# A change to a kernel

A Trainium2 kernel in raw Bass. Each change is traced through the code before it is run; then its result is given, and at the end why.

## The inputs

From the reference program:

~~~python
kernel_name = 'mk_vit_tower_d1_tok_img2048_r4_ff6c5d'
~~~

The reference program's inputs, by name, type and shape:

~~~text
x: float32 [16, 192, 64, 2]
L0_tok_log_dt: float32 [192]
L0_tok_B_ri: float32 [192, 64, 2]
L0_tok_inv_A_real: float32 [192, 64]
L0_tok_A_imag: float32 [192, 64]
L0_attn_Wq: float32 [512, 512]
L0_attn_Wk: float32 [512, 512]
L0_attn_Wv: float32 [512, 1024]
L0_attn_Wg: float32 [512, 1024]
L0_attn_Wo: float32 [1024, 512]
L0_attn_g_norm_weight: float32 [128]
L0_ffn_W_gate: float32 [16, 512]
L0_ffn_W_qkv: float32 [1536, 512]
~~~

## The kernel

This version passes the check below. Parts that the changes do not touch are left out, as marked.

~~~python
from contextlib import ExitStack
from dataclasses import dataclass
import numpy as np
import concourse.bass as bass
from concourse import mybir
F32 = mybir.dt.float32
F32R = mybir.dt.float32r
BF16 = mybir.dt.bfloat16
ALU = mybir.AluOpType
ACT = mybir.ActivationFunctionType
AX = mybir.AxisListType.X
P = 128
BATCH, T, D = 16, 192, 512
NS = 64
PAIRS = BATCH // 2
TP = 2 * T
NT = TP // P
KC = D // P
EPS = 1e-5
UNITS = 4
HCH = 16
# ... lines 22 to 25 left out
NL = NB0 + NB1 + NA
# ... lines 27 to 32 left out
FH, FD = 16, 32
# ... lines 34 to 41 left out
    def __init__(self, sem, per, step=1):
        self.sem, self.per, self.step = sem, per, step
    def prime(self, eng):
        eng.sem_inc(self.sem, self.per * self.step + 1)
    def at(self, i, k):
        return i * (self.per * self.step) + ((self.per + k) * self.step + 1)
# ... lines 48 to 71 left out
def stage_p(nc, sem, sb, psum, ident, d):
# ... lines 73 to 91 left out
    turn = sb("turn", [P, 2, HCH, NL])
# ... lines 93 to 173 left out
    PB = [4, 5, 6, 7]
    WQ, WK, WV, WG = 0, 1, 2, 4
# ... lines 176 to 256 left out
    def scalar(act):
# ... lines 258 to 260 left out
        nc.scalar.activation(ex, prm[:, 0:2, :], ACT.Exp).then_inc(par_act, 1)
# ... lines 262 to 270 left out
        def angle_size(c):
            q = c[1] % 2
            act.wait_ge(reduced.sem, chunk_at(reduced, c, 1))
            nc.scalar.activation(turn[:, q], ang[:, q], ACT.Abs).then_inc(trig_step.sem, 1)
        def sines(c):
# ... lines 276 to 280 left out
            nc.scalar.activation(cs[:, q], turn[:, q], ACT.Sin, scale=-1.0, bias=half_pi)
            if c == (0, 0):
                half_angles()
        def decay_exp(c):
            q = c[1] % 2
            act.wait_ge(decayed.sem, chunk_at(decayed, c, 1))
            nc.scalar.activation(mag[:, q], mag[:, q], ACT.Exp).then_inc(trig.sem, 1)
# ... lines 288 to 322 left out
        def v_evac(u, f):
# ... lines 324 to 326 left out
            bank = PB[(6 * u[1] + 2 + f) % 4]
            nc.scalar.activation(vs[:, f], psum[:, bank, :], ACT.Copy).then_inc(v_out.sem, 1)
        def g_tanh(u, f):
# ... lines 330 to 332 left out
            bank = PB[(6 * u[1] + 4 + f) % 4]
            nc.scalar.activation(gs[:, f], psum[:, bank, :], ACT.Tanh, scale=0.5).then_inc(tanh.sem, 1)
# ... lines 335 to 383 left out
    def vector(dve):
# ... lines 385 to 391 left out
        V = nc.vector
# ... lines 393 to 402 left out
        def reduce(c):
# ... lines 404 to 411 left out
            chain.then(V.tensor_scalar(turn[:, q], ang[:, q], INV_2PI, ROUND, ALU.mult, ALU.add))
            chain.then(V.tensor_scalar(turn[:, q], turn[:, q], ROUND, None, ALU.subtract))
            f2 = lambda x: x.rearrange("p h l -> p (h l)")
            chain.then(V.scalar_tensor_tensor(f2(ang[:, q]), f2(turn[:, q]), -C1, f2(ang[:, q]), ALU.mult, ALU.add))
            chain.then(V.scalar_tensor_tensor(f2(ang[:, q]), f2(turn[:, q]), -C2, f2(ang[:, q]), ALU.mult, ALU.add))
            chain.then(V.scalar_tensor_tensor(f2(ang[:, q]), f2(turn[:, q]), -C3, f2(ang[:, q]), ALU.mult, ALU.add))
# ... lines 418 to 493 left out
        def rope(u, n):
            dve.wait_ge(qk_sum.sem, qk_sum.of(u, n + 1))
            dve.wait_ge(rope_rows.sem, rope_rows.of(step_of(u, -1), n + 1))
            bank = PB[(6 * u[1] + n) % 4]
            tab = rope_t[:, bass.ds(u[0] * UNITS + u[1], 1), :].rearrange("p o f -> p (o f)")
            x = psum[:, bank, :].rearrange("p (h s f) -> p h s f", h=RH, s=2)
            b = rt[:, n, 1].rearrange("p (h s f) -> p h s f", h=RH, s=2)
            V.tensor_tensor(rt[:, n, 0].rearrange("p (x f) -> p x f", f=32),
                            psum[:, bank, :].rearrange("p (x f) -> p x f", f=32),
# ... lines 503 to 505 left out
        def gates(u, f):
            dve.wait_ge(tanh.sem, tanh.of(u, f + 1))
            bank = PB[(6 * u[1] + 4 + f) % 4]
            V.scalar_tensor_tensor(gs[:, f], gs[:, f], 1.0, psum[:, bank, :], ALU.add, ALU.mult).then_inc(gated.sem, 1)
# ... lines 510 to 563 left out
    def gpsimd(pool):
# ... lines 565 to 579 left out
        def moving(u):
# ... lines 581 to 588 left out
            elif f == 0:
# ... lines 590 to 641 left out
    def tensor(pe):
# ... lines 643 to 677 left out
        def slot(u):
# ... lines 679 to 685 left out
            elif valid(nxt):
# ... lines 687 to 694 left out
            if valid(u):
                pe.wait_ge(gated.sem, gated.of(prev, 1))
                project(u, WV, 2).then_inc(v_sum.sem, 1)
                pe.wait_ge(gated.sem, gated.of(prev, 2))
                project(u, WV + 1, 3).then_inc(v_sum.sem, 1)
# ... lines 700 to 706 left out
        def first():
# ... lines 708 to 716 left out
            project(u, WV, 2).then_inc(v_sum.sem, 1)
            project(u, WV + 1, 3).then_inc(v_sum.sem, 1)
# ... lines 719 to 742 left out
def stage_q(nc, sem, sb, psum, ident, d, units):
# ... lines 744 to 796 left out
    SB = [0, 1]
# ... lines 798 to 849 left out
    def sync(sp, f):
# ... lines 851 to 862 left out
        def slot(i, back, ahead):
            if ahead:
# ... lines 865 to 875 left out
            if ahead:
# ... lines 877 to 909 left out
    def scalar(act, f):
# ... lines 911 to 942 left out
        def slot(i, back, ahead):
            if i == 0:
                act.wait_ge(const_in, 32)
            if ahead:
# ... lines 947 to 955 left out
            for t in range(1, NT):
                o_squares(i, 2 * t)
                if ahead:
# ... lines 959 to 962 left out
                if ahead:
# ... lines 964 to 987 left out
    def vector(dve, f):
        for s in (s_mask, y_ready, y_low, residual):
            s.prime(dve)
        V = nc.vector
        dve.wait_ge(const_in, 32)
        def masked(i, h):
            dve.wait_ge(s_sum.sem, s_sum.at(i, h // 2 + 1))
            dve.wait_ge(pv_sum.sem, pv_sum.at(i, h - 1))
            for c, kt in ((slice(0, 2 * T), 0), (slice(2 * T, SW), 2)):
                last = V.scalar_tensor_tensor(st[:, h % 2, c], psum[:, SB[h % 2], c], gk[:, kt, h:h + 1], mask[:, c],
# ... lines 998 to 1023 left out
        def slot(i, back, ahead):
# ... lines 1025 to 1035 left out
            for m in range(1, HG):
# ... lines 1037 to 1045 left out
                elif m > 1:
# ... lines 1047 to 1051 left out
                if not ahead and m == 1:
# ... lines 1053 to 1094 left out
    def tensor(pe, f):
# ... lines 1096 to 1104 left out
        def scores(i, m):
# ... lines 1106 to 1111 left out
            for kt, (to, qs) in enumerate(KEYS):
                for odd in range(2):
                    rows_h = slice(RK * odd, RK * odd + RK)
                    last = nc.tensor.matmul(psum[:, SB[odd], to], kT[rows_h, i % 2, m, cols(kt)],
                                            qT[rows_h, i % 2, m, qs], start=True, stop=True)
            last.then_inc(s_sum.sem, 1)
        def values(i, h):
            pe.wait_ge(s_mask.sem, s_mask.at(i, h + 1))
            if h == 0:
                pe.wait_ge(v_in[i % 2].sem, v_in[i % 2].at(i // 2, 1))
            pe.wait_ge(y_ready.sem, y_ready.at(i, h - 2 if h >= 2 else h - 1))
            if (i, h) == (0, 1):
                units["v_evacuated"](pe, 1)
            if (i, h) == (0, 2):
                units["gated"](pe, 0)
            hv = slice(h * RV, (h + 1) * RV)
            o = lambda t: psum[:, OB[h % 3], t * RV:(t + 1) * RV]
            vt = lambda t: v[i % 2][:, t, hv]
            s = lambda a, b: st[:, h % 2, a:b]
            nc.tensor.matmul(o(0), s(0, P), vt(0), start=True, stop=True)
            nc.tensor.matmul(o(1), s(2 * T - P, 2 * T), vt(1), start=True, stop=True)
            nc.tensor.matmul(o(2), s(2 * T, SW), vt(2), start=True, stop=False, skip_group_check=True)
            nc.tensor.matmul(o(2)[0:R], s(P, T), vt(0), start=False, stop=False, skip_group_check=True)
            last = nc.tensor.matmul(o(2)[R:P], s(T, T + R), vt(1), start=False, stop=True, skip_group_check=True)
            last.then_inc(pv_sum.sem, 1)
# ... lines 1137 to 1158 left out
        def slot(i, back, ahead):
            scores(i, 0)
            if ahead:
# ... lines 1162 to 1169 left out
            values(i, 0)
            scores(i, 1)
            if back:
                if ahead:
# ... lines 1174 to 1177 left out
            values(i, 1)
            if back:
                if ahead:
# ... lines 1181 to 1186 left out
            for m in range(1, 3):
                if back:
                    wo(i - 1, m - 1, 0)
                values(i, 2 * m)
                scores(i, m + 1)
                if ahead:
# ... lines 1193 to 1198 left out
                values(i, 2 * m + 1)
                if ahead:
# ... lines 1201 to 1206 left out
            values(i, 6)
            if ahead:
# ... lines 1209 to 1214 left out
            values(i, 7)
            if ahead:
# ... lines 1217 to 1265 left out
def stage_f(nc, sem, sb, psum, ident, d, ended):
# ... lines 1267 to 1269 left out
    HB = 4
    QW = TP + R
    FULL = 2 * FH // HB
    NS_F = FULL + FH // 2
# ... lines 1274 to 1276 left out
    qs_odd = sb("q_stack_odd", [P, FH, QW], F32R)
    yn = sb("y_normed", [P, 2, FH, FD])
# ... lines 1279 to 1282 left out
    sel = sb("picked_rows", [P, 2, NT, FH, FD])
    pr = sb("probs", [P, 2, 512])
    lg_first = sb("v_spread_odd", [P, TP])
    vr_odd = lg_first[:, 0:NB * FD]
    qs_even = sb("q_stack_even", [P, FH, QW], F32R)
# ... lines 1288 to 1298 left out
    lg = sb("logits", [P, 5, NT, FH])
    sm = sb("gate_small", [P, 4, 4])[:, :, 0:NT]
    mx = sb("row_max", [P, 4, HB])
    dsum = sb("den_sums", [P, NT, FH])
    den = sb("den", [P, FH])
# ... lines 1304 to 1306 left out
    yT = sb("y_heads_t", [P, FH // HB, P])
# ... lines 1308 to 1313 left out
    gw = sb("wgate_split", [P, KC, 2, FH], F32R)
    gw_raw = sb("wgate_raw", [P, KC, FH])
    desc = sb("desc", [P, FH])
    maskb = sb("mask_f", [P, P + R], BF16)
    identb = sb("ident_b", [P, P], BF16)
# ... lines 1319 to 1325 left out
    const_in = sem("const_in_f")
    gw_split = sem("gate_weight_split")
    w_in = [sem(f"wf_in{q}") for q in range(NW)]
    w_high = sem("wf_high_ready")
    w_low = sem("wf_low_ready")
    half_ready = sem("half_ready_f")
    h_in = [Signal(sem(f"h2_in{q}"), 1, 48) for q in range(NH)]
    mean_var = Signal(sem("mean_var_f"), 1)
    pool_s = Signal(sem("pool_chain_scales"), 3)
    pool_k = Signal(sem("pool_chain_k"), 3)
    pool_v = Signal(sem("pool_chain_v"), 4)
    rstd = Signal(sem("rstd_ready_f"), 1)
    normed = Signal(sem("x2_rows"), NT)
    x_sum = Signal(sem("x2_transposed"), NT)
    x_high = Signal(sem("x2_high_ready"), NT)
    x_low = Signal(sem("x2_low_ready"), NT)
    lgt_sum = Signal(sem("logits_t_summed"), 1)
    lgt_out = Signal(sem("logits_t_evacuated"), 1)
    lg_sum = Signal(sem("logits_summed"), 1)
    dve_f = Signal(sem("dve_chain_f"), 7)
    dve_g = Signal(sem("dve_chain_gate"), 2)
    lg_read = Signal(sem("logits_read"), 1)
    lg_less = Signal(sem("logits_less_max"), 1)
    lg_exp = Signal(sem("logits_exp"), 1)
    gate_inv = Signal(sem("gate_inverted"), 1)
    q_sum = Signal(sem("q_t_summed"), KC)
    q_high = Signal(sem("q_t_high_ready"), KC)
    q_low = Signal(sem("q_t_low_ready"), KC)
    q_stacked = Signal(sem("q_stacked"), 1, 16 * 16)
    k_sum = Signal(sem("k_summed_f"), NT)
    v_sum = Signal(sem("v_summed_f"), NT)
    k_picked = Signal(sem("k_picked"), NT)
    v_picked = Signal(sem("v_picked"), NT)
    k_ready = Signal(sem("k_shared_ready"), 1)
    v_ready = Signal(sem("v_shared_ready"), 1)
    v_stored = Signal(sem("v_shared_stored"), 1, 16)
    v_spread = Signal(sem("v_shared_spread"), 1, 48)
    k_stacked = Signal(sem("k_stacked"), 1)
    kt_sum = Signal(sem("k_stack_transposed"), 1)
    kt_out = Signal(sem("k_stack_evacuated"), 1)
    s_sum = Signal(sem("scores_summed_f"), NS_F)
    s_max = Signal(sem("scores_max_negative"), NS_F)
    probs = Signal(sem("probs_ready"), NS_F)
    p_turned = Signal(sem("probs_turned"), NS_F)
    y_sum = Signal(sem("y_summed"), NV)
    yt_out = Signal(sem("y_heads_evacuated"), NT)
    yr_sum = Signal(sem("y_rows_transposed"), NT)
    inv = Signal(sem("denominator_inverted"), NT)
    y_norm = Signal(sem("y_normed"), NT)
    added = Signal(sem("y_added"), NT)
# ... lines 1376 to 1384 stand in the diff
    def lg_bank(i):
        return 7 if i else 5
    def q_bank(i, c):
        return (6, 7 if i else 4, 6, 7)[c]
    def k_bank(i, t):
        return (7 if i else 0, 6, 7)[t]
    def v_bank(i, t):
        return (6, 6 if i else 0, 6)[t]
    def cols(t):
        return slice((0, 2 * P, P)[t], (0, 2 * P, P)[t] + P)
# ... lines 1395 to 1400 stand in the diff
        return range(HB * (n % 4), HB * (n % 4) + HB) if n < FULL else range(2 * (n - FULL), 2 * (n - FULL) + 2)
    def keys_of(n):
        return P if n < FULL else T
    def place_of(n):
        if n == FULL - 1:
            return turned_even, 0
        if n < FULL:
            return (turned_even, 512 * n) if n < 4 else (turned_odd, 512 * (n - 4))
        return (turned_even, 512 + T * 2 * (n - FULL)) if n < FULL + 4 else (turned_odd, T * 2 * (n - FULL - 4))
    def slot_of(n):
        m, at = place_of(n)
        return m[:, at:at + len(heads_of(n)) * keys_of(n)]
    def four_heads(n, a, b):
        m, at = place_of(n)
        w = keys_of(n)
        rows = slice(a * B, (a + 1) * B)
        if n < FULL:
            return m[rows, at:at + HB * w].rearrange("p (h n) -> p h n", h=HB)[:, :, b * B:(b + 1) * B]
        k = b * B
        return m[rows, at:at + HB * w].rearrange("p (s k n) -> p s k n", s=2, n=R)[:, :, k // R:k // R + (5 if b < 4 else 2):4 if b < 4 else 1,
                                                                                   k % R:k % R + B]
    def freed(g):
        i, n = divmod(g, NS_F)
        return y_sum.at(i - 1, 3) if n < 4 else y_sum.at(i, (0, 1, 2)[(n >= 7) + (n >= 12)])
    def steps(step):
        for i in range(PAIRS):
            for n in range(NS_F):
                step(i, n, i > 0, i + 1 < PAIRS, i + 2 < PAIRS)
    def sync(sp):
        for s in (*h_in, *stored, q_stacked, v_stored, v_spread):
            s.prime(sp)
        h2 = d["h2"].rearrange("(b t) f -> t b f", t=T)
        out = d["out"].rearrange("(b t) f -> t b f", t=T)
        def load_h(i):
            if i >= NH:
                sp.wait_ge(stored[i % NH].sem, stored[i % NH].at(i // NH - 1, 1))
            s, h = h_in[i % NH], hin[:, i % NH]
            sp.dma_start(h[:, 0:2], h2[0:P, 2 * i:2 * i + 2]).then_inc(s.sem, 16)
            sp.dma_start(h[0:R, 2], h2[P:T, 2 * i]).then_inc(s.sem, 16)
            sp.dma_start(h[R:P, 2], h2[P:T, 2 * i + 1]).then_inc(s.sem, 16)
        def store(i, t):
            sp.wait_ge(added.sem, added.at(i, t + 1))
            s, h = stored[i % NH], hin[:, i % NH, t]
            if t < 2:
                sp.dma_start(out[0:P, 2 * i + t], h).then_inc(s.sem, 16)
            else:
                sp.dma_start(out[P:T, 2 * i], h[0:R]).then_inc(s.sem, 16)
                sp.dma_start(out[P:T, 2 * i + 1], h[R:P]).then_inc(s.sem, 16)
        def q_stack(i):
            sp.wait_ge(q_low.sem, q_low.at(i, KC))
# ... lines 1451 to 1453 left out
            for s in range(4):
                src = (q_high_rows, q_high_rows, q_low_rows, q_low_rows)[s]
                for h in range(4):
                    sp.dma_start(qsT[i % 2][s * FD:(s + 1) * FD, h:FH:4].bitcast(F32),
# ... lines 1458 to 1468 left out
        def constants():
# ... lines 1470 to 1472 left out
            sp.dma_start(identb[:, :], d["ident_b"]).then_inc(const_in, 16)
# ... lines 1474 to 1485 left out
                    if i + 3 == PAIRS - 1:
                        ended["stored"](sp)
                    if i + 3 < PAIRS:
                        load_h(i + 3)
                if i + 1 < PAIRS:
                    q_stack(i + 1)
                store(i, 0)
                store(i, 1)
                if i + 1 < PAIRS:
                    spread_v(i + 1)
            store(PAIRS - 1, 2)
            for i in range(PAIRS - NH, PAIRS):
                sp.wait_ge(stored[i % NH].sem, stored[i % NH].at(i // NH, 1))
        return {"constants": constants, "weight": weight, "rows": load_h, "run": run}
    def scalar(act):
        for s in (normed, x_high, lgt_out, lg_exp, q_high, kt_out, probs, yt_out):
            s.prime(act)
        def norm(i, t):
            act.wait_ge(rstd.sem, rstd.at(i, 1))
            act.wait_ge(x_sum.sem, x_sum.at(i, t - 1 if t >= 2 else 0))
            nc.scalar.activation(x2[:, t % 2], hin[:, i % NH, t], ACT.Identity, scale=rs[:, 2, t:t + 1],
                                 bias=rs[:, 3, t:t + 1]).then_inc(normed.sem, 1)
        def x_split(i, t):
            act.wait_ge(x_sum.sem, x_sum.at(i, t + 1))
            act.wait_ge(v_sum.sem, v_sum.at(i - 1, t + 1))
            nc.scalar.activation(xhi[:, :, cols(t)],
                                 psum[:, xt_bank(i, t), :].rearrange("p (k n) -> p k n", k=KC),
                                 ACT.Copy).then_inc(x_high.sem, 1)
        def logits_evac(i):
            act.wait_ge(lgt_sum.sem, lgt_sum.at(i, 1))
            act.wait_ge(lg_sum.sem, lg_sum.at(i - 1, 1))
            nc.scalar.activation(logits_t(i), psum[0:2 * FH, lg_bank(i), 0:TP], ACT.Copy).then_inc(lgt_out.sem, 1)
        def logits_exp(i):
            act.wait_ge(lg_less.sem, lg_less.at(i, 1))
            nc.scalar.activation(lg[:, 4], lg[:, 1], ACT.Exp).then_inc(lg_exp.sem, 1)
        def q_split(i, c):
            act.wait_ge(q_sum.sem, q_sum.at(i, c + 1))
            act.wait_ge(q_stacked.sem, q_stacked.at(i, 0))
            nc.scalar.activation(qhi[c], psum[:, q_bank(i, c), 0:TP].rearrange("p (b n) -> p b n", b=2), ACT.Copy,
                                 scale=SCALE_F).then_inc(q_high.sem, 1)
        def kt_evac(i):
            act.wait_ge(kt_sum.sem, kt_sum.at(i, 1))
            act.wait_ge(s_sum.sem, s_sum.at(i - 1, 0))
            both = psum[:, KTB, 0:TP].rearrange("p (b n) -> p b n", b=2)
            nc.scalar.activation(ksT[:, i % 2, :, 0:T], both, ACT.Copy)
            nc.scalar.activation(ksT[:, i % 2, :, T:T + P], both[:, :, 0:P], ACT.Copy).then_inc(kt_out.sem, 1)
        def exps(g):
            i, n = divmod(g, NS_F)
            t, heads, w = tile_of(n), heads_of(n), keys_of(n)
            act.wait_ge(s_max.sem, s_max.at(0, g + 1))
            act.wait_ge(p_turned.sem, p_turned.at(0, g - 1))
# ... lines 1537 to 1543 stand in the diff
            act.wait_ge(y_sum.sem, y_sum.at(i, t + 1 if t < 2 else NV))
            act.wait_ge(yr_sum.sem, yr_sum.at(i, t))
            nc.scalar.activation(yT[:, :, :].rearrange("p j (a n) -> p a j n", a=4),
                                 psum[:, YB[0]:YB[3] + 1, 0:P].rearrange("p a (j n) -> p a j n", j=HB), ACT.Copy
                                 ).then_inc(yt_out.sem, 1)
        def step(i, n, back, ahead, beyond):
            g = NS_F * i + n
            if n == 0 and ahead:
                logits_evac(i + 1)
            if g + 1 < LAST:
                exps(g + 1)
            if ahead:
                if n < KC:
                    q_split(i + 1, n)
                if n == 1:
                    logits_exp(i + 1)
                if n == 12:
                    kt_evac(i + 1)
            if beyond:
                if n in (9, 10):
                    norm(i + 2, n - 9)
                if n in (11, 13, 14):
                    x_split(i + 2, n // 2 - 5 if n < 14 else 2)
                if n == 12:
# ... lines 1568 to 1574 stand in the diff
            nc.scalar.activation(gw[:, :, 0], gw_raw[:, :, :], ACT.Copy).then_inc(gw_split, 1)
        def weight(n):
            act.wait_ge(w_in[n], 16)
            if n == 1:
                ended["weights_split"](act)
            nc.scalar.activation(w_hi[ORDER[n]][:, :, :], raw[:, :, :], ACT.Copy).then_inc(w_high, 1)
        def run():
            logits_exp(0)
            q_split(0, 0)
            q_split(0, 1)
            weight(2)
            q_split(0, 2)
            q_split(0, 3)
            norm(1, 0)
            norm(1, 1)
            x_split(1, 0)
            norm(1, 2)
            x_split(1, 1)
            kt_evac(0)
            x_split(1, 2)
            ended["stored"](act)
            exps(0)
            steps(step)
            y_evac(PAIRS - 1, 2)
        return {"gate_weight": gate_weight, "weight": weight, "norm": norm, "x_split": x_split, "logits_evac": logits_evac,
                "run": run}
    def vector(dve):
        for s in (mean_var, x_low, dve_f, dve_g, lg_read, lg_less, gate_inv, q_low, k_picked, v_picked, k_stacked,
                  s_max, p_turned, inv, y_norm):
            s.prime(dve)
        V = nc.vector
        flat = lambda x: x.rearrange("p k n -> p (k n)")
        def gate_weight():
            dve.wait_ge(gw_split, 1)
            V.tensor_tensor(gw[:, :, 1], gw_raw[:, :, :], gw[:, :, 0].bitcast(F32), ALU.subtract).then_inc(gw_split, 1)
        def weight(n, part):
            dve.wait_ge(w_high, n + 1)
            k = slice(part * KC // 2, (part + 1) * KC // 2)
            V.tensor_tensor(flat(w_lo[ORDER[n]][:, k]), flat(raw[:, k]), flat(w_hi[ORDER[n]][:, k].bitcast(F32)),
                            ALU.subtract).then_inc(w_low, 1)
        def row_stats(i):
            dve.wait_ge(h_in[i % NH].sem, h_in[i % NH].at(i // NH, 1))
            dve.wait_ge(rstd.sem, rstd.at(i - 1, 1))
            for t in range(NT):
                V.bn_stats(stats[:, t], hin[:, i % NH, t])
            dve.drain()
            for t in range(NT):
                last = V.bn_aggr(mv[:, t], stats[:, t])
            last.then_inc(mean_var.sem, 1)
        def x_split(i, t):
            dve.wait_ge(x_high.sem, x_high.at(i, t + 1))
            V.tensor_tensor(xlo[:, :, cols(t)], psum[:, xt_bank(i, t), :].rearrange("p (k n) -> p k n", k=KC),
                            xhi[:, :, cols(t)].bitcast(F32), ALU.subtract).then_inc(x_low.sem, 1)
        def choose(i):
            c = Chain(dve, dve_f, i)
            dve.wait_ge(lg_sum.sem, lg_sum.at(i, 1))
            both = psum[:, lg_bank(i), TP:TP + NT * 2 * FH].rearrange("p (t s f) -> p t s f", t=NT, s=2)
            c.then(V.tensor_copy(lg[:, 3], both[:, :, 0]))
            V.tensor_tensor(lg[:, 0], lg[:, 3], both[:, :, 1], ALU.add).then_inc(lg_read.sem, 1)
            dve.wait_ge(lg_read.sem, lg_read.at(i, 1))
            c.then(V.reduce_max(sm[:, 0], lg[:, 0], AX))
            V.tensor_tensor(lg[:, 1], lg[:, 0], bcast(sm[:, 0], 2, FH), ALU.subtract).then_inc(lg_less.sem, 1)
            dve.wait_ge(lg_less.sem, lg_less.at(i, 1))
            c.then(V.tensor_scalar(lg[:, 2], lg[:, 1], 0.0, None, ALU.is_equal))
            c.then(V.tensor_tensor(lg[:, 2], lg[:, 2], bcast(desc[:, :], 1, NT), ALU.mult))
            c.then(V.reduce_max(sm[:, 1], lg[:, 2], AX))
            c.then(V.tensor_tensor(lg[:, 2], lg[:, 2], bcast(sm[:, 1], 2, FH), ALU.subtract))
            c.then(V.tensor_scalar(lg[:, 3], lg[:, 2], 0.0, None, ALU.is_equal))
            c.done()
        def gate(i):
            c = Chain(dve, dve_g, i)
            dve.wait_ge(lg_exp.sem, lg_exp.at(i, 1))
            c.then(V.reduce_sum(sm[:, 2], lg[:, 4], AX))
            dve.wait_ge(v_ready.sem, v_ready.at(i, 0))
            c.then(V.reciprocal(sm[:, 3], sm[:, 2]))
            dve.sem_inc(gate_inv.sem, 1)
            c.done()
        def q_split(i, c):
            dve.wait_ge(q_high.sem, q_high.at(i, c + 1))
            V.scalar_tensor_tensor(qlo[c], psum[:, q_bank(i, c), 0:TP].rearrange("p (b n) -> p b n", b=2), SCALE_F,
                                   qhi[c].bitcast(F32), ALU.mult, ALU.subtract).then_inc(q_low.sem, 1)
        def pick(i, x, t):
            total, out, ready = ((k_sum, k_picked, k_ready), (v_sum, v_picked, v_ready))[x]
            dve.wait_ge(total.sem, total.at(i, t + 1))
            dve.wait_ge(ready.sem, ready.at(i, 0))
            V.tensor_tensor(sel[:, x, t], psum[:, (k_bank, v_bank)[x](i, t), :].rearrange("p (h f) -> p h f", h=FH),
                            bcast(lg[:, 3, t], 2, FD), ALU.mult).then_inc(out.sem, 1)
        def k_stack(i):
            dve.wait_ge(k_ready.sem, k_ready.at(i, 1))
            dve.wait_ge(kt_sum.sem, kt_sum.at(i, 0))
            k = bcast(sel[:, 0, :, 0], 2, 2)
            V.tensor_copy(ks[:, :, 0:4:2], k)
            dve.drain()
            V.tensor_tensor(ks[:, :, 1:4:2], k, ks[:, :, 0:4:2].bitcast(F32), ALU.subtract).then_inc(k_stacked.sem, 1)
        def row_max(g):
            n = g % NS_F
# ... lines 1671 to 1677 stand in the diff
            dve.wait_ge(probs.sem, probs.at(0, g + 1))
            dve.wait_ge(y_sum.sem, freed(g))
            V.transpose(slot_of(n), pr[:, g % 2, 0:len(heads_of(n)) * keys_of(n)]).then_inc(p_turned.sem, 1)
        def normalise(i, t):
            dve.wait_ge(y_norm.sem, y_norm.at(i, t))
            dve.wait_ge(yr_sum.sem, yr_sum.at(i, t + 1))
# ... lines 1684 to 1696 stand in the diff
                normalise(i - 1, 2)
            elif n < KC and ahead:
# ... lines 1699 to 1710 stand in the diff
                if n == 5:
                    pick(i + 1, 0, 0)
                if n == 7:
                    pick(i + 1, 0, 1)
                if n == 8:
                    pick(i + 1, 0, 2)
                if n == 11:
                    k_stack(i + 1)
                if n == 12:
                    pick(i + 1, 1, 1)
                if n == 14:
                    pick(i + 1, 1, 2)
            if beyond:
                if n == 7:
                    row_stats(i + 2)
                if n in (11, 13, 14):
                    x_split(i + 2, n // 2 - 5 if n < 14 else 2)
        def run():
            q_split(0, 1)
            weight(2, 0)
            q_split(0, 2)
            weight(2, 1)
            q_split(0, 3)
            gate(0)
            for t in range(NT):
                pick(0, 0, t)
            ended["stored"](dve)
            pick(0, 1, 0)
            x_split(1, 0)
            pick(0, 1, 1)
            k_stack(0)
            x_split(1, 1)
            pick(0, 1, 2)
            x_split(1, 2)
            row_max(0)
            row_max(1)
            steps(step)
            normalise(PAIRS - 1, 2)
        return {"gate_weight": gate_weight, "weight": weight, "row_stats": row_stats, "x_split": x_split,
                "choose": choose, "q_split": q_split, "run": run}
    def gpsimd(pool):
        for s in (pool_s, pool_k, pool_v, rstd, k_ready, v_ready, added):
            s.prime(pool)
        G = nc.gpsimd
        def constants():
            G.memset(half, -0.5)
            G.memset(eps, EPS)
            G.memset(minus, -1.0).then_inc(half_ready, 1)
            pool.wait_ge(half_ready, 1)
        def scales(i):
# ... lines 1761 to 1769 left out
        def k_shared(i):
            c = Chain(pool, pool_k, i)
            pool.wait_ge(k_picked.sem, k_picked.at(i, NT))
# ... lines 1773 to 1775 left out
        def v_shared(i):
            c = Chain(pool, pool_v, i)
            pool.wait_ge(v_picked.sem, v_picked.at(i, NT))
# ... lines 1779 to 1783 left out
        def add_rows(i, t):
            pool.wait_ge(y_norm.sem, y_norm.at(i, t + 1))
            h = hin[:, i % NH, t]
            G.tensor_tensor(h, h, yn[:, (NT * i + t) % 2].rearrange("p h f -> p (h f)"), ALU.add
# ... lines 1788 to 1809 left out
    def tensor(pe):
        for s in (x_sum, lgt_sum, lg_sum, q_sum, k_sum, v_sum, kt_sum, s_sum, y_sum, yr_sum):
            s.prime(pe)
        mm = nc.tensor.matmul
        def x_transposes(i, t):
            pe.wait_ge(normed.sem, normed.at(i, t + 1))
            for k in range(KC):
                last = nc.tensor.transpose(psum[:, xt_bank(i, t), k * P:(k + 1) * P], x2[:, t % 2, k * P:(k + 1) * P],
                                           ident[:, :])
            last.then_inc(x_sum.sem, 1)
        def logits(i):
            pe.wait_ge(gw_split, 2)
            pe.wait_ge(x_low.sem, x_low.at(i, NT))
            out = lambda m: psum[0:m, lg_bank(i), 0:TP]
            for k in range(KC):
                mm(out(2 * FH), gw[:, k].rearrange("p s f -> p (s f)"), xhi[:, k, :], start=k == 0, stop=False,
                   skip_group_check=True)
                last = mm(out(FH), gw[:, k, 0], xlo[:, k, :], start=False, stop=k == KC - 1, skip_group_check=True)
            last.then_inc(lgt_sum.sem, 1)
        def logit_rows(i):
            pe.wait_ge(lgt_out.sem, lgt_out.at(i, 1))
            for t in range(NT):
                o = TP + t * 2 * FH
                last = nc.tensor.transpose(psum[:, lg_bank(i), o:o + 2 * FH], logits_t(i)[:, cols(t)],
                                           ident[0:2 * FH, 0:2 * FH])
            last.then_inc(lg_sum.sem, 1)
        def q_proj(i, c):
            if i == 0:
                pe.wait_ge(w_low, 4)
            n, fs = 0, slice(c * P, (c + 1) * P)
            for k in range(KC):
                for w, x in ((w_hi, xhi), (w_hi, xlo), (w_lo, xhi)):
                    last = mm(psum[:, q_bank(i, c), 0:TP], w[WQ][:, k, fs], x[:, k, :], start=n == 0, stop=n == 3 * KC - 1)
                    n += 1
            last.then_inc(q_sum.sem, 1)
        def kv_proj(i, w, t, part):
            ts = cols(t)
            bank, s = ((k_bank(i, t), k_sum), (v_bank(i, t), v_sum))[w - WK]
            for k in range(KC)[part]:
                for n, (x, ww) in enumerate(((xhi, w_hi), (xhi, w_lo), (xlo, w_hi))):
                    last = mm(psum[:, bank, :], x[:, k, ts], ww[w][:, k, :], start=(k, n) == (0, 0),
                              stop=(k, n) == (KC - 1, 2))
            if k == KC - 1:
                last.then_inc(s.sem, 1)
        ALL, FORE, REST = slice(0, KC), slice(0, KC // 2), slice(KC // 2, KC)
        def k_transposes(i):
            pe.wait_ge(k_stacked.sem, k_stacked.at(i, 1))
            both = psum[:, KTB, 0:TP].rearrange("p (b n) -> p b n", b=2)
            for t in range(NT):
                last = nc.tensor.transpose(both[:, t, 0:P] if t < 2 else both[:, :, P:T],
                                           ks[:, t].rearrange("p s f -> p (s f)").bitcast(F32), ident[:, :])
            last.then_inc(kt_sum.sem, 1)
        def scores(g):
            i, n = divmod(g, NS_F)
            t, heads = tile_of(n), heads_of(n)
# ... lines 1865 to 1872 stand in the diff
                for x, h in enumerate(heads):
                    last = mm(bank[:, x], qsT[i % 2][:, h, t * (QW - P):t * (QW - P) + P], ksT[:, i % 2, t, 0:P],
                              start=False, stop=x == len(heads) - 1, skip_group_check=True)
            else:
                for x, h in enumerate(heads):
# ... lines 1878 to 1884 stand in the diff
            for b in range(2 * NT):
                for c in classes:
                    for a in range(4):
                        if b < blocks(a):
                            n = FULL + 2 * c if t == 2 else 4 * t + c
                            last = mm(psum[c * B:(c + 1) * B, YB[a], 0:P].rearrange("p (h n) -> p h n", h=HB),
                                      vr[i % 2][a * B:(a + 1) * B, v_block(a, b)], four_heads(n, a, b),
                                      start=b == 0, stop=b == blocks(a) - 1)
            last.then_inc(y_sum.sem, 1)
        def values(i, j):
            if j < NT:
                pe.wait_ge(yt_out.sem, yt_out.at(i, j))
            if j == 0:
                pe.wait_ge(v_spread.sem, v_spread.at(i, 1))
            pe.wait_ge(p_turned.sem, p_turned.at(i, 4 * (j + 1)))
            if j < 2:
                products(i, j, lambda a, b: 4 * j + b, range(4), lambda a: a + 1)
            else:
                products(i, 2, lambda a, b: 4 * (a // 2) + b if b < 4 else b + 4, range(2 * j - 4, 2 * j - 2),
                         lambda a: 5 + a % 2)
# ... lines 1905 to 1911 stand in the diff
            j = i + 1
            if ahead:
                if n == 0:
                    pe.wait_ge(v_picked.sem, v_picked.at(i, 3))
                    q_proj(j, 0)
                    logit_rows(j)
                if n == 1:
                    pe.wait_ge(lg_read.sem, lg_read.at(j, 1))
                    q_proj(j, 1)
                if n in (2, 3):
                    pe.wait_ge(q_low.sem, q_low.at(j, n - 1))
                    q_proj(j, n)
            if n == 3 and back:
                if ahead:
                    pe.wait_ge(q_low.sem, q_low.at(j, 3))
                y_rows(i - 1, 2)
            if ahead:
                if n == 4:
                    pe.wait_ge(q_low.sem, q_low.at(j, 4))
                    kv_proj(j, WK, 0, FORE)
                if n == 5:
                    kv_proj(j, WK, 0, REST)
                if n == 6:
                    if back:
                        pe.wait_ge(y_norm.sem, y_norm.at(i - 1, 3))
# ... lines 1937 to 1945 stand in the diff
                    kv_proj(j, WK, 1, REST)
                if n == 8:
                    pe.wait_ge(y_norm.sem, y_norm.at(i, 1))
                    kv_proj(j, WK, 2, ALL)
# ... lines 1950 to 1986 stand in the diff
                scores(g + 2)
# ... lines 1988 to 1995 stand in the diff
            q_proj(0, 1)
            pe.wait_ge(q_low.sem, q_low.at(0, 1))
            q_proj(0, 2)
            ended["added"](pe)
            q_proj(0, 3)
            kv_proj(0, WK, 0, ALL)
            pe.wait_ge(q_low.sem, q_low.at(0, 3))
            kv_proj(0, WK, 1, ALL)
            pe.wait_ge(q_low.sem, q_low.at(0, 4))
            kv_proj(0, WK, 2, ALL)
            pe.wait_ge(k_picked.sem, k_picked.at(0, 2))
            pe.wait_ge(w_low, 6)
            kv_proj(0, WV, 0, ALL)
            x_transposes(1, 0)
            kv_proj(0, WV, 1, ALL)
            x_transposes(1, 1)
            pe.wait_ge(v_picked.sem, v_picked.at(0, 1))
            kv_proj(0, WV, 2, ALL)
            pe.wait_ge(k_picked.sem, k_picked.at(0, 3))
            k_transposes(0)
            pe.wait_ge(x_low.sem, x_low.at(1, 1))
            x_transposes(1, 2)
            pe.wait_ge(v_picked.sem, v_picked.at(0, 2))
            scores(0)
            pe.wait_ge(kt_out.sem, kt_out.at(0, 1))
            logits(1)
            scores(1)
            pe.wait_ge(lg_read.sem, lg_read.at(0, 1))
            steps(step)
            values(PAIRS - 1, NV - 1)
            y_rows(PAIRS - 1, 2)
        return {"x_transposes": x_transposes, "logits": logits, "logit_rows": logit_rows, "q_proj": q_proj, "run": run}
    return Stage(sync, scalar, vector, gpsimd, tensor)
def program(nc, d):
    with ExitStack() as outer:
        def sem(name):
            return outer.enter_context(nc.semaphore(name))
        def scope(stack):
            def sb(name, shape, dt=F32):
                return stack.enter_context(nc.sbuf_tensor(name, shape, dt))
            return sb
        ident = scope(outer)("ident", [P, P])
        psum = outer.enter_context(nc.psum_tensor("psum", [P, 8, 512], F32))
        with ExitStack() as s:
            units, last_unit = stage_p(nc, sem, scope(s), psum, ident, d)
        with ExitStack() as s:
            retention, prefetch, prefetch_more, ended = stage_q(nc, sem, scope(s), psum, ident, d, last_unit)
        with ExitStack() as s:
            attention = stage_f(nc, sem, scope(s), psum, ident, d, ended)
        with nc.Block() as block:
# ... lines 2046 to 2100 left out
    return ca, rope, cr, mf.astype(mybir.dt.np(BF16)), np.eye(P, dtype=f), np.eye(P).astype(mybir.dt.np(BF16))
def kernel(**inputs):
# ... lines 2103 to 2108 left out
    both = lambda a: np.concatenate([a.T, a.T])
# ... lines 2110 to 2118 left out
    desc = np.broadcast_to(np.arange(FH, 0, -1, dtype=np.float32), (P, FH))
# ... lines 2120 to 2138 left out
~~~

## The check

Each version is built for the chip and then run in the instruction-level simulator with its race detector on. The run must end, and the outputs must be finite and agree with the reference within bounds. A version can fail by a data race, a semaphore race, a deadlock, NaN or inf, wrong values, a read of memory that it has not written, or a refusal by the build. The simulator fills memory that was never written with NaN and refuses most reads of bytes that still belong to an earlier tile.

## Change 1, to the kernel above

~~~diff
--- before.py
+++ after.py
@@ -1376,9 +1376,10 @@
     stored = [Signal(sem(f"rows_stored{q}"), 1, 64) for q in range(NH)]
     WQ, WK, WV = 0, 1, 2
     SB = [0, 1]
+    SB_LAST = [0, 1, 6]
+    VALUES, VALUES_LAST = (4, 8, 12), (6, 10, 13)
     YB = [2, 3, 4, 5]
     KTB = 7
-    YRB = [7, 7, 6]
     LAST = PAIRS * NS_F
     def xt_bank(i, t):
         return ((4, 0, 1), (1, 4, 1), (7, 7, 7))[min(i, 2)][t]
@@ -1395,6 +1396,11 @@
     def logits_t(i):
         m = sel[:, 0, 0].rearrange("p h f -> p (h f)") if i else lg_first
         return m[0:2 * FH, 0:TP]
+    def s_bank(g):
+        i, n = divmod(g, NS_F)
+        return SB[g % 2] if i + 1 < PAIRS else SB_LAST[n % 3]
+    def yr_bank(i, t):
+        return 6 if t == 2 and i + 2 != PAIRS else 7
     def tile_of(n):
         return 0 if n < FULL // 2 else 1 if n < FULL else 2
     def heads_of(n):
@@ -1537,7 +1543,7 @@
             act.wait_ge(y_norm.sem, y_norm.at(i - 1, t + 1))
             for x, h in enumerate(heads):
                 c = slice(x * w, (x + 1) * w)
-                last = nc.scalar.activation(pr[:, g % 2, c], psum[:, SB[g % 2], c], ACT.Exp,
+                last = nc.scalar.activation(pr[:, g % 2, c], psum[:, s_bank(g), c], ACT.Exp,
                                             bias=mx[:, g % 3, x:x + 1], accum_out=dsum[:, t, h:h + 1])
             last.then_inc(probs.sem, 1)
         def y_evac(i, t):
@@ -1568,7 +1574,9 @@
                     norm(i + 2, 2)
             if n == 0 and back:
                 y_evac(i - 1, 2)
-            if n in (5, 9):
+            if ahead and n in (5, 9):
+                y_evac(i, n // 4 - 1)
+            if not ahead and n in (7, 11):
                 y_evac(i, n // 4 - 1)
         def gate_weight():
             act.wait_ge(const_in, 64)
@@ -1671,7 +1679,7 @@
             nh, w = len(heads_of(n)), keys_of(n)
             dve.wait_ge(s_sum.sem, s_sum.at(0, g + 1))
             dve.wait_ge(probs.sem, probs.at(0, g - 2))
-            V.reduce_max(mx[:, g % 3, 0:nh], psum[:, SB[g % 2], 0:nh * w].rearrange("p (h n) -> p h n", h=nh), AX,
+            V.reduce_max(mx[:, g % 3, 0:nh], psum[:, s_bank(g), 0:nh * w].rearrange("p (h n) -> p h n", h=nh), AX,
                          negate=True).then_inc(s_max.sem, 1)
         def turn(g):
             n = g % NS_F
@@ -1684,13 +1692,16 @@
             V.reciprocal(den[:, :], dsum[:, t]).then_inc(inv.sem, 1)
             dve.wait_ge(inv.sem, inv.at(i, t + 1))
             dve.wait_ge(added.sem, added.at(i, t - 1))
-            V.tensor_tensor(yn[:, (NT * i + t) % 2], psum[:, YRB[t], :].rearrange("p (h f) -> p h f", h=FH),
+            V.tensor_tensor(yn[:, (NT * i + t) % 2], psum[:, yr_bank(i, t), :].rearrange("p (h f) -> p h f", h=FH),
                             bcast(den[:, :], 2, FD), ALU.mult).then_inc(y_norm.sem, 1)
         def step(i, n, back, ahead, beyond):
             g = NS_F * i + n
-            turn(g)
+            if ahead:
+                turn(g)
             if g + 2 < LAST:
                 row_max(g + 2)
+            if not ahead:
+                turn(g)
             if n == 3 and back:
                 if ahead:
                     q_split(i + 1, 3)
@@ -1699,12 +1710,13 @@
                 if n == 0:
                     choose(i + 1)
                 q_split(i + 1, n)
-            if n == 6:
+            if n == (6 if ahead else 8):
                 normalise(i, 0)
-            if n == 10:
+            if n == 12 and not ahead:
                 normalise(i, 1)
-                if ahead:
-                    pick(i + 1, 1, 0)
+            if n == 10 and ahead:
+                pick(i + 1, 1, 0)
+                normalise(i, 1)
             if ahead:
                 if n == 4:
                     gate(i + 1)
@@ -1865,8 +1877,13 @@
             if n == 0:
                 pe.wait_ge(kt_out.sem, kt_out.at(i, 1))
                 pe.wait_ge(q_stacked.sem, q_stacked.at(i, 1))
-            pe.wait_ge(probs.sem, probs.at(0, g - 1))
-            bank = psum[:, SB[g % 2], 0:len(heads) * keys_of(n)].rearrange("p (h n) -> p h n", h=len(heads))
+            if i + 1 < PAIRS or n < 2:
+                pe.wait_ge(probs.sem, probs.at(0, g - 1))
+            elif n == 2:
+                pe.wait_ge(v_picked.sem, v_picked.at(i, NT))
+            else:
+                pe.wait_ge(probs.sem, probs.at(0, g - 2))
+            bank = psum[:, s_bank(g), 0:len(heads) * keys_of(n)].rearrange("p (h n) -> p h n", h=len(heads))
             if t < 2:
                 mm(bank, identb[:, :], bcast(maskb[:, 0:P], 1, len(heads)), start=True, stop=False,
                    skip_group_check=True)
@@ -1878,7 +1895,7 @@
                     for b in range(2):
                         mm(bank[:, x], qsT[i % 2][:, h, P + b * R:2 * P + b * R], ksT[:, i % 2, b, x * P:x * P + T],
                            start=(x, b) == (0, 0), stop=False, skip_group_check=True)
-                last = mm(psum[:, SB[g % 2], P:2 * P].rearrange("p (h n) -> p h n", h=2), identb[:, :],
+                last = mm(psum[:, s_bank(g), P:2 * P].rearrange("p (h n) -> p h n", h=2), identb[:, :],
                           bcast(maskb[:, P:P + R], 1, 2), start=False, stop=True, skip_group_check=True)
             last.then_inc(s_sum.sem, 1)
         def products(i, t, v_block, classes, blocks):
@@ -1905,7 +1922,7 @@
         def y_rows(i, t):
             pe.wait_ge(yt_out.sem, yt_out.at(i, t + 1))
             for c in range(FH // HB):
-                last = nc.tensor.transpose(psum[:, YRB[t], :].rearrange("p (c j f) -> p j c f", c=4, j=HB)[:, c], yT[:, c],
+                last = nc.tensor.transpose(psum[:, yr_bank(i, t), :].rearrange("p (c j f) -> p j c f", c=4, j=HB)[:, c], yT[:, c],
                                            ident[:, :])
             last.then_inc(yr_sum.sem, 1)
         def side(i, n, back, ahead, beyond):
@@ -1937,9 +1954,11 @@
                     else:
                         pe.wait_ge(q_low.sem, q_low.at(j, 3))
                     kv_proj(j, WK, 1, FORE)
-            if n == 6:
-                if ahead:
-                    pe.wait_ge(k_picked.sem, k_picked.at(j, 1))
+            if n == 6 and ahead:
+                pe.wait_ge(k_picked.sem, k_picked.at(j, 1))
+                y_rows(i, 0)
+            if n == 8 and not ahead:
+                pe.wait_ge(y_norm.sem, y_norm.at(i - 1, 3))
                 y_rows(i, 0)
             if ahead:
                 if n == 7:
@@ -1950,37 +1969,37 @@
                 if n == 9:
                     pe.wait_ge(k_picked.sem, k_picked.at(j, 2))
                     kv_proj(j, WV, 0, FORE)
-            if n == 10:
-                if ahead:
-                    pe.wait_ge(k_picked.sem, k_picked.at(j, 3))
-                else:
-                    pe.wait_ge(y_norm.sem, y_norm.at(i, 1))
+                if n == 10:
+                    kv_proj(j, WV, 0, REST)
+            if n == 10 and ahead:
+                pe.wait_ge(k_picked.sem, k_picked.at(j, 3))
+                y_rows(i, 1)
+            if n == 12 and not ahead:
+                pe.wait_ge(y_norm.sem, y_norm.at(i, 1))
                 y_rows(i, 1)
             if ahead:
-                if n == 10:
-                    kv_proj(j, WV, 0, REST)
                 if n == 11:
+                    pe.wait_ge(v_picked.sem, v_picked.at(j, 1))
+                    kv_proj(j, WV, 1, FORE)
                     pe.wait_ge(y_norm.sem, y_norm.at(i, 2))
                     if beyond:
                         x_transposes(i + 2, 0)
-                    pe.wait_ge(v_picked.sem, v_picked.at(j, 1))
-                    kv_proj(j, WV, 1, FORE)
                 if n == 12:
                     kv_proj(j, WV, 1, REST)
                     if beyond:
                         pe.wait_ge(x_low.sem, x_low.at(i + 2, 1))
                     k_transposes(j)
                 if n == 13:
+                    pe.wait_ge(v_picked.sem, v_picked.at(j, 2))
+                    kv_proj(j, WV, 2, FORE)
                     pe.wait_ge(kt_out.sem, kt_out.at(j, 1))
                     if beyond:
                         x_transposes(i + 2, 1)
-                    pe.wait_ge(v_picked.sem, v_picked.at(j, 2))
-                    kv_proj(j, WV, 2, FORE)
                 if n == 14:
+                    kv_proj(j, WV, 2, REST)
                     if beyond:
                         pe.wait_ge(x_low.sem, x_low.at(i + 2, 2))
                         x_transposes(i + 2, 2)
-                    kv_proj(j, WV, 2, REST)
         def step(i, n, back, ahead, beyond):
             g = NS_F * i + n
             if g + 2 < LAST:
@@ -1988,8 +2007,9 @@
             side(i, n, back, ahead, beyond)
             if n == 0 and back:
                 values(i - 1, NV - 1)
-            if n in (4, 8, 12):
-                values(i, n // 4 - 1)
+            at = VALUES if ahead else VALUES_LAST
+            if n in at:
+                values(i, at.index(n))
             if n == 15 and beyond:
                 logits(i + 2)
         def run():
~~~

### Trace

1. Hunks in order.
 - Constants: `YRB` goes; `SB_LAST = [0, 1, 6]`, `VALUES`, `VALUES_LAST` come.
 - `s_bank(g)`: score bank, three-way (0, 1, 6) for the last pair. `yr_bank(i, t)`: bank 6 only for t=2 and i != 6, else 7.
 - `exps` and `row_max` read `s_bank(g)`.
 - ACT `step`: last pair evacuates y at n=7, 11 instead of 5, 9.
 - DVE `step`: last pair runs `row_max(g + 2)` before `turn(g)`; `normalise` moves to n=8, 12 there; with `ahead`, `pick(i + 1, 1, 0)` precedes `normalise(i, 1)`.
 - `scores`: waits change for the last pair (`probs` g-2, `v_picked` at n=2).
 - `y_rows`: bank through `yr_bank`; last pair at n=8 with a new wait, and at n=12.
 - PE `side`: WV projections move ahead of `y_rows(i, 1)` and of `x_transposes`.
 - PE `step`: `values` at 6, 10, 13 for the last pair.

2. Constants. FULL = 2*16/4 = 8, NS_F = 16, PAIRS = 8, so the last pair is i=7, g=112..127. `values` with j=2 takes classes 0,1 and j=3 classes 2,3, so four values per pair; `at.index(n)` gives 0, 1, 2, and the fourth follows `steps`. `n // 4 - 1` at n=7, 11 gives 0, 1. The counts agree.

3. Entry into the rotation. g=110, 111 use banks 0, 1. g=112 gets bank 0 and g=113 bank 1, with n < 2 keeping `probs.at(0, g - 1)`, that is exps through g-2 = 110 and 111. Those are the last readers of those banks. g=114 gets bank 6. From n=3, `probs.at(0, g - 2)` means exps through g-3, the previous occupant (115 after 112, 117 after 114, 127 after 124). `row_max` of that occupant precedes its exps through `s_max`. Closed.

4. Who else holds bank 6 when g=114 is written in PE step (7,0)? For pair 7, `v_bank` is 6 for all t; `pe.wait_ge(v_picked.sem, v_picked.at(i, NT))` waits for the third pick. q and k uses of bank 6 precede the V projections on waits of their own. `yr_bank(5, 2)` is 6, but `normalise(5, 2)` is awaited by `y_norm.at(i - 1, 3)` at n=6 of i=6. `yr_bank(6, 2)`: 6 + 2 = 8, so bank 7, and no row transpose of pair 6 lands in bank 6. Closed by the `v_picked` wait. That pick is at DVE step (6,14), and its projection at PE step (6,14), so nothing circular.

5. Does stale accumulation state in bank 6 matter? Every score tile begins with `start=True`. The Trainium skill's PSUM page says such a matmul clears the bits over the whole bank of the quadrants it writes; the output covers 128 partitions. Widths are 512 or 384 columns, within one bank. No stale sum.

6. Bank 7 in the last pair. `y_rows(6, 2)` at PE step (7,3) writes bank 7. Previous users: `normalise(6, 1)`, awaited as `y_norm.at(i, 2)` at step (6,11), and `k_transposes(7)`, whose evacuation is awaited by `kt_out.at(j, 1)` at (6,13), outside `if beyond`. Next `y_rows(7, 0)` waits `y_norm.at(i - 1, 3)`, the reader of that bank; `y_rows(7, 1)` waits `y_norm.at(i, 1)`. `y_rows(7, 2)` uses bank 6, last held by g=126; it waits `yt_out.at(7, 3)`, behind `y_sum` 4, behind `p_turned` 16, behind all exps. Closed.

7. Can `row_max(g + 2)` ahead of `turn(g)` lock up? `row_max(g+2)` needs scores(g+2), which needs exps through g-1; its own wait `probs.at(0, g)` is the same. exps(g-1) needs turns through g-3 by `p_turned.at(0, g - 1)` with g replaced. Turns through g-1 are already issued. First trip: scores(114) needs only picks; `row_max(114)` needs exps 111. Trip two: scores(115) comes after `values(6, 3)`, which needs turn 111, executed in step (6,15). No cycle. `mx[:, g % 3]`: slot (g+2)%3 was read by exps(g-1), which has completed. `pr[g % 2]` keeps its wait on turn g-2. Closed.

8. Later `values` against `freed`. turn n=7..11 needs `y_sum.at(7, 1)`, `values(7, 0)` at PE step 6. That needs turns 0..3 and `yt_out.at(7, 0)`, given by ACT step 0. PE step 6 first issues scores n=8, needing exps through n=5, hence turns through 3. DVE step 7 `row_max` for n=9 needs PE step 7, after that value step. Fine. turn n=12 needs `values(7, 1)` at PE step 10, which needs turns through 7 and `yt_out.at(7, 1)` from ACT step 7. ACT step 7 runs exps n=8 first: row_max(8) at DVE step 6, turns through 6, and `y_norm.at(6, 3)` from DVE step 3. All earlier. Closed.

9. The side work of the last pair. PE step 8 `y_rows(7, 0)` needs `yt_out.at(7, 1)`, ACT step 7; DVE step 8 does row_max(10), turn(8), then `normalise(7, 0)`, needing only PE step 8. ACT step 11 `y_evac(7, 1)` needs `y_sum` 2 (PE 10) and `yr_sum.at(7, 1)` (PE 8); exps n=12 before it needs row_max(12) at DVE step 10. PE step 12 then finds `yt_out.at(7, 2)` and `y_norm.at(7, 1)`; `normalise(7, 1)` follows at DVE 12. PE step 13 `values(7, 2)` needs turns through 11. ACT `y_evac(7, 2)` after `steps` needs `values(7, 3)` and `yr_sum` 2. Nothing waits forward.

10. Reordering for `ahead`. n=10: `kv_proj(j, WV, 0, REST)` continues bank 6, opened at n=9; then `k_picked.at(j, 3)` frees bank 7 before `y_rows(i, 1)`. DVE now does the pick (needing the first PE item) and then the normalise (needing the second): the same order as PE. n=11: the WV wait `v_picked.at(j, 1)` is met at DVE step 10, then `y_norm.at(i, 2)` precedes the bank-7 transposes. n=13: `v_picked.at(j, 2)` is given by DVE step 12; `kt_out.at(j, 1)` still stands before `x_transposes(i + 2, 1)`. n=14: `kv_proj` REST finishes before `x_low.at(i + 2, 2)` and the transpose; DVE picks V tile 2 before splitting x tile 2.

11. Is `xhi` overwritten under a projection that moved? ACT `x_split` keeps `v_sum.at(i - 1, t + 1)`: tile t of the old x is read out by then, and DVE's `xlo` write follows `x_high`. Moving the projection earlier on PE only brings that count forward. Closed by that wait.

12. Left out: the body of the pool's run, and of the sync engine partly. The pool cannot touch PSUM by the Trainium skill's PSUM page, and the order of `y_norm` increments it consumes (tiles 0, 1, 2 per pair) is kept. Every old `YRB` use in the shown code is replaced, and each semaphore retains one incrementing engine.

13. Weighing. No fault found. The riskiest new access is the score write of g=114 into bank 6, closed by `v_picked.at(i, NT)`; next is the row_max/turn swap, closed by the count in step 7. The forecast is that the version passes.

Verdict before the run: it passes the check (chance of passing: 90 in 100).

### Result

The version passed the check. It also gave the right result on a Trainium2 chip.

## Why change 1 passed

A near version failed with a data race:

~~~text
PsumBankConflict: PSUM bank conflict (core 0): DVE READ(psum) and the earlier PE WRITE(psum) both use PSUM bank 6, partitions 0-31, and nothing orders them: the earlier instruction is PE instruction #6602 and engine DVE is only synchronized with PE instructions through #6598.
Prior Instruction I-16245 :  PE Matmult out=[dt.float32@psum_set+3168:[[4096, 128], [128, 4], [1, 32]]] in=[dt.float32@ident_set:[[128, 128], [1, 128]], dt.float32@y_heads_t_set+384:[[512, 128], [1, 128]]] start_tensor_calc=True stop_tensor_calc=True is_transpose=True tile_size=(128, 128) tile_position=(0, 0)  update:S[y_rows_transposed]++1
[cut]
~~~

From that version to this one:

~~~diff
--- before.py
+++ after.py
@@ -1381,5 +1381,4 @@
     YB = [2, 3, 4, 5]
     KTB = 7
-    YRB = [7, 7, 6]
     LAST = PAIRS * NS_F
     def xt_bank(i, t):
@@ -1401,4 +1400,6 @@
         i, n = divmod(g, NS_F)
         return SB[g % 2] if i + 1 < PAIRS else SB_LAST[n % 3]
+    def yr_bank(i, t):
+        return 6 if t == 2 and i + 2 != PAIRS else 7
     def tile_of(n):
         return 0 if n < FULL // 2 else 1 if n < FULL else 2
@@ -1692,5 +1693,5 @@
             dve.wait_ge(inv.sem, inv.at(i, t + 1))
             dve.wait_ge(added.sem, added.at(i, t - 1))
-            V.tensor_tensor(yn[:, (NT * i + t) % 2], psum[:, YRB[t], :].rearrange("p (h f) -> p h f", h=FH),
+            V.tensor_tensor(yn[:, (NT * i + t) % 2], psum[:, yr_bank(i, t), :].rearrange("p (h f) -> p h f", h=FH),
                             bcast(den[:, :], 2, FD), ALU.mult).then_inc(y_norm.sem, 1)
         def step(i, n, back, ahead, beyond):
@@ -1922,5 +1923,5 @@
             pe.wait_ge(yt_out.sem, yt_out.at(i, t + 1))
             for c in range(FH // HB):
-                last = nc.tensor.transpose(psum[:, YRB[t], :].rearrange("p (c j f) -> p j c f", c=4, j=HB)[:, c], yT[:, c],
+                last = nc.tensor.transpose(psum[:, yr_bank(i, t), :].rearrange("p (c j f) -> p j c f", c=4, j=HB)[:, c], yT[:, c],
                                            ident[:, :])
             last.then_inc(yr_sum.sem, 1)
@@ -1958,4 +1959,5 @@
                 y_rows(i, 0)
             if n == 8 and not ahead:
+                pe.wait_ge(y_norm.sem, y_norm.at(i - 1, 3))
                 y_rows(i, 0)
             if ahead:
~~~

The place most likely to break is bank 6 in the last pair. `SB_LAST = [0, 1, 6]` makes it a score bank, while `y_rows(6, 2)` still runs at PE step (7,3). `return 6 if t == 2 and i + 2 != PAIRS else 7` sends that transpose to bank 7, since 6 + 2 = 8.

The near version kept `YRB = [7, 7, 6]`. At step (7,3) PE issues `scores(117)`; there n = 5 and 5 % 3 = 2, so the bank is 6. The four transposes of `y_rows(6, 2)` follow into the same bank. The message fits: its output offset 3168 is 6*512 + 96, its input is the last of the four `yT` chunks (offset 384), and DVE is ordered only through #6598, four instructions before #6602. The read is likely `row_max(117)`, whose only wait on PE is the scores' `s_sum`; the message does not print it. The transposes also overwrite those scores.

Deciding rule: accesses of two engines to one bank and quadrant need an order. The message states it, and the Trainium skill's PSUM page makes it a hardware error.

In bank 7, `pe.wait_ge(y_norm.sem, y_norm.at(i - 1, 3))` puts `normalise(6, 2)` before `y_rows(7, 0)`. The ACT chain also orders them: exps n=8 waits for that count before `y_evac(7, 0)`. Dropping the wait alone was not run.

The trace in hindsight. Steps 4 and 6 decided it: no row transpose of pair 6 lands in bank 6, and bank 7 is free for it. Step 4 asked about g=114, which the `v_picked` wait settles; the near version's clash likely came at g=117, the next bank-6 tile, which the `yr_bank` line settles.

Step 12 is false in "each semaphore retains one incrementing engine": `gw_split` is incremented by ACT (`activation(gw[:, :, 0]`) and by DVE (`tensor_tensor(gw[:, :, 1]`), ordered by `dve.wait_ge(gw_split, 1)`. Nothing in the verdict hangs on it. Step 9 is too narrow in "needing only PE step 8": `normalise(7, 0)` also waits for `added.at(i, t - 1)`, the pool's count through tile 1 of pair 6, which needs nothing from the last pair's steps.

The remaining counts hold on recount. Step 12 names left-out pool and sync lines; the pass settles for the simulator that they leave no race or deadlock here, and the chip run gave the right result.

To carry over. When a change gives a PSUM bank a second role for part of a loop, list the bank's other writers in those same iterations, including work carried over from the previous pair, and check that each is moved or ordered against every reader of the new tiles.
